# A change to a kernel

A Trainium2 kernel in raw Bass. Each change is traced through the code before it is run; then its result is given, and at the end why.

## The inputs

From the reference program:

~~~python
kernel_name = 'mk_conv_attn_hybrid_d2_conv_nchw512_r2_9337fd'
~~~

The reference program's inputs, by name, type and shape:

~~~text
x: float32 [4, 256, 32, 32]
L0_conv_gn_weight: float32 [256]
L0_conv_gn_bias: float32 [256]
L0_conv_qkv_w: float32 [768, 256]
L0_conv_qkv_b: float32 [768]
L0_conv_out_w: float32 [256, 256]
L0_conv_out_b: float32 [256]
L1_attn_qW1: float32 [256, 256]
L1_attn_qW2: float32 [256, 256]
L1_attn_kW1: float32 [256, 256]
L1_attn_kW2: float32 [256, 256]
L1_attn_vW1: float32 [256, 256]
L1_attn_vW2: float32 [256, 256]
L1_attn_aWq: float32 [256, 256]
L1_attn_aWk: float32 [256, 256]
L1_attn_aWv: float32 [256, 256]
L1_attn_Wout: float32 [256, 256]
L1_ffn_gate_w: float32 [256, 8]
L1_ffn_w1: float32 [8, 256, 1024]
L1_ffn_b1: float32 [8, 1024]
L1_ffn_w2: float32 [8, 1024, 256]
L1_ffn_b2: float32 [8, 256]
L1_ffn_ln_g: float32 [256]
L1_ffn_ln_b: float32 [256]
~~~

## The kernel

This version passes the check below. Parts that the changes do not touch are left out, as marked.

~~~python
from contextlib import ExitStack
import concourse.bass as bass
from concourse import mybir
P = 128
ALU = mybir.AluOpType
ACT = mybir.ActivationFunctionType
AXX = mybir.AxisListType.X
F32 = mybir.dt.float32
F32R = mybir.dt.float32r
I32 = mybir.dt.int32
PASSES = ((0, 0), (0, 1), (1, 0))
WQ, WK, Q1, K1, V1, AQ, AK, VO, QA, KA, VA, VB = range(12)
DIRECT = 7
def at(turn, per_turn, n):
    return turn * per_turn + n
def hybrid_block_kernel(nc, x, qT, kT, v_w, oT, qk_b, v_b, out_b, gn, W1, W2T, a_qk, a_vT, Wout,
                        gate_w, w1, b1, w2, b2, ln_g, ln_b, out):
    B, C, T = x.shape
    KC = C // P
    NT = T // P
    HALF = 512
    NH = T // HALF
    TOK = B * T
    TILES = TOK // P
    E = gate_w.shape[1]
    FF = w1.shape[2]
    FC = FF // P
    GROUP = C // 32
    STEP = 256
    SUB = STEP // P
    STEPS = TOK * 2 // STEP + E
    COLS = STEPS * SUB
    GN_EPS = LN_EPS = 1e-5
    SKIP = 2 * TOK
# ... lines 35 to 37 left out
    acc_d = nc.dram_tensor("acc_rows", (TOK, C), F32, kind="Internal").ap()
    xf_d = nc.dram_tensor("xf_rows", (TOK, C), F32, kind="Internal").ap()
    acc_t = acc_d.rearrange("(t p) c -> p t c", p=P)
    xf_t = xf_d.rearrange("(t p) c -> p t c", p=P)
    w1_d = w1.rearrange("e (k p) f -> e p k f", p=P)
    w2_d = w2.rearrange("e (f p) d -> e p f d", p=P)
    ctx = ExitStack()
    with ctx:
        def psum(name, cols):
            return ctx.enter_context(nc.psum_tensor(name, [P, cols], F32))
        def sem(name):
            return ctx.enter_context(nc.semaphore(name))
        def sb(name, shape, dt=F32, scope=ctx):
            return scope.enter_context(nc.sbuf_tensor(name, shape, dt))
        ps = psum("ps", 8 * 512)
        def bank(n, cols=512, count=1):
            return ps[:, n * 512:(n - 1 + count) * 512 + cols]
        ident = sb("ident", [P, P])
        before = sb("before", [P, P])
# ... lines 57 to 63 left out
        def bs(name, shape, dt=F32):
            return sb(name, shape, dt, batch_scope)
# ... lines 66 to 115 left out
        v32 = sb("v32", [P, NT, C], F32, here)
        vk = [sb(f"vk{i}", [P, 2, C], F32R, here) for i in range(2)]
        here.close()
        hold_r2 = sb("hold_r2", [P, 4096], F32, batch_scope)
        batch_scope.close()
        route_scope = ExitStack()
        def rs(name, shape, dt=F32):
            return sb(name, shape, dt, route_scope)
        expert_of = ctx.enter_context(nc.sbuf_tensor("expert_of", [P, STEPS], I32))
        gather_at = sb("gather_at", [P, COLS], I32)
        scatter_at = sb("scatter_at", [P, COLS], I32)
        slot_w = sb("slot_w", [P, COLS])
        top8 = rs("top8", [P, TILES, 8])
        top_i = rs("top_i", [P, TILES, 8], mybir.dt.uint32)
        top_f = rs("top_f", [P, TILES, 8])
        exps = rs("exps", [P, TILES, E])
        zsum = rs("zsum", [P, TILES])
        zinv = rs("zinv", [P, TILES])
        is_top = [rs(f"is_top{k}", [P, TILES, E]) for k in range(2)]
# ... lines 135 to 139 left out
        cnt_f = rs("cnt_f", [P, E])
        cnt_i = rs("cnt_i", [P, E], I32)
        cnt_s = rs("cnt_s", [P, E], I32)
        need = rs("need", [P, E])
        ends_t = [rs(f"ends{i}", [P, E]) for i in range(2)]
        base = rs("base", [P, E])
        past = rs("past", [P, STEPS, E])
        expert_f = rs("expert_f", [P, STEPS])
        slot_f = [rs(f"slot_f{k}", [P, TILES]) for k in range(2)]
        slot_i = [rs(f"slot_i{k}", [P, TILES], I32) for k in range(2)]
        lo_i = [rs(f"lo_i{k}", [P, TILES], I32) for k in range(2)]
        hi_i = [rs(f"hi_i{k}", [P, TILES], I32) for k in range(2)]
        lo_f = [rs(f"lo_f{k}", [P, TILES]) for k in range(2)]
        hi_f = [rs(f"hi_f{k}", [P, TILES]) for k in range(2)]
        number_i = rs("number_i", [P, TILES], I32)
        number = rs("number", [P, TILES])
        pick_lo = rs("pick_lo", [P, 4, P])
# ... lines 157 to 163 left out
        def es(name, shape, dt=F32):
            return sb(name, shape, dt, ex_scope)
        w1r = es("w1r", [P, 2, KC * FF])
        w2r = es("w2r", [P, 2, FC * C])
# ... lines 168 to 177 left out
        now_g = es("now_g", [P, 2, SUB], I32)
# ... lines 179 to 183 left out
        S = {}
        def signal(name):
            S[name] = sem(name)
            return S[name]
        pool_held = signal("pool_held")
# ... lines 189 to 247 left out
        tables = signal("tables")
        own_r = signal("own_r")
        w1_in = [signal(f"w1_in{n}") for n in range(2)]
        w2_in = [signal(f"w2_in{n}") for n in range(2)]
        b_in = [signal(f"b_in{n}") for n in range(2)]
        ws_act = signal("ws_act")
        ws_dve = signal("ws_dve")
        ws_pool = signal("ws_pool")
        g_in = [signal(f"g_in{n}") for n in range(2)]
        idx_g = signal("idx_g")
        idx_s = signal("idx_s")
        xt_mm = signal("xt_mm")
# ... lines 260 to 268 left out
        added = signal("added")
# ... lines 270 to 274 left out
        R = [("u", 0, 0, 0), ("u", 0, 0, 1), ("u", 1, 0, 0), ("u", 1, 0, 1),
# ... lines 276 to 280 left out
        RG = len(R)
        R_DVE = [sum(k != "v" for k, *_ in R[:g + 1]) for g in range(RG)]
        RD = R_DVE[-1]
        R_BANKS = (4, 5, 6, 7)
        block = ctx.enter_context(nc.Block())
        POWS = 1 + NT + 2
        PJ = 12
        def ends(eng, b, semaphores):
            for s in semaphores:
                eng.wait_ge(s, at(b, 1, 1))
        RAW_IN = 14 * 16
        ROW_IN = 9 * 16
        @block.sync
        def _(sp):
# ... lines 295 to 302 left out
            sp.dma_start(vb_col[:, :], v_b).then_inc(w_in, 16)
            with nc.allow_non_contiguous_dma(reason="rows read by every partition"):
                sp.dma_start(o_row[:, :], out_b.to_broadcast((P, C))).then_inc(w_in, 16)
                sp.dma_start(g_row[:, :], ln_g.to_broadcast((P, C))).then_inc(w_in, 16)
                sp.dma_start(b_row[:, :], ln_b.to_broadcast((P, C))).then_inc(w_in, 16)
            for k in range(KC):
                sp.dma_start(gate_sb[:, k, :], gate_w[k * P:(k + 1) * P, :]).then_inc(w_in, 16)
            sp.sem_inc(sp_end, 1)
            def image(b, last):
                sp.wait_ge(r_ready, at(b, 1, 1))
                sp.sem_inc(sp_held, 1)
                sp.dma_start(acc_t[:, bass.ds(b * NT, NT), :], tok[:, :, :]).then_inc(stored, 16)
                sp.wait_ge(xf_ready, at(b, 1, 1))
                sp.sem_inc(sp_held, 1)
                sp.dma_start(xf_t[:, bass.ds(b * NT, NT), :], xf[:, :, :]).then_inc(stored, 16)
                if not last:
                    sp.dma_start(xn[:, :, :], x_d[b + 1] if isinstance(b, int) else
                                 x_d[bass.ds(b + 1, 1)].rearrange("b p k t -> (b p) k t")
                                 ).then_inc(x_in, 16)
                sp.wait_ge(stored, at(b, 32, 32))
                sp.sem_inc(sp_end, 1)
            with sp.Fori(0, B - 1) as b:
                image(b, False)
            image(B - 1, True)
            sp.wait_ge(tables, 3)
            ends(sp, B, (pe_end, act_end, dve_end, pool_end))
            def expert_load(s, n, first):
                if not first:
                    sp.wait_ge(ws_act, at(s, 8, -8))
                    sp.sem_inc(sp_held, 1)
                    sp.wait_ge(ws_dve, at(s, 4, -4))
                    sp.sem_inc(sp_held, 1)
                    sp.wait_ge(ws_pool, at(s, 4, -4))
                    sp.sem_inc(sp_held, 1)
                e = sp.value_load(expert_of[0:1, bass.ds(s, 1)], min_val=0, max_val=E - 1)
                sp.dma_start(w1r[:, n, :].rearrange("p (k f) -> p k f", k=KC),
                             w1_d[bass.ds(e, 1)].rearrange("e p k f -> (e p) k f")).then_inc(w1_in[n], 16)
                sp.dma_start(w2r[:, n, :].rearrange("p (f c) -> p f c", f=FC),
                             w2_d[bass.ds(e, 1)].rearrange("e p f c -> (e p) f c")).then_inc(w2_in[n], 16)
                if not first:
                    sp.wait_ge(h_act, at(s, FC, -FC))
                    sp.sem_inc(sp_held, 1)
                    sp.wait_ge(y_dve, at(s, 1, -1))
                    sp.sem_inc(sp_held, 1)
                sp.dma_start(b1t[:, n, :], b1[bass.ds(e, 1)].rearrange("e p f -> (e p) f")
                             ).then_inc(b_in[n], 16)
                sp.dma_start(b2t[:, n, :], b2[bass.ds(e, 1), :].to_broadcast((P, C))).then_inc(b_in[n], 16)
            expert_load(0, 0, True)
            expert_load(1, 1, True)
            with sp.Fori(1, STEPS // 2) as i:
                for n in range(2):
                    expert_load(i * 2 + n, n, False)
            sp.wait_ge(added, STEPS * SUB * 16)
            ends(sp, B + 1, (pe_end, act_end, dve_end))
            G = TILES // 4
            for g in range(2):
                sp.dma_start(rows[:, g % 2, :, :], acc_t[:, 4 * g:4 * g + 4, :]).then_inc(r_in[g % 2], 16)
            def piece(g, n, more):
                sp.wait_ge(o_act, at(g, 1, 1))
                sp.wait_ge(o_dve, at(g, 1, 1))
                b = g // NH
                sp.dma_start(out_d[b, :, :, n * HALF:(n + 1) * HALF],
                             cols_out[:, n, :, :]).then_inc(o_out[n], 16)
                if more:
                    sp.dma_start(rows[:, n, :, :], acc_t[:, bass.ds((g + 2) * 4, 4), :]).then_inc(r_in[n], 16)
            for g in range(G):
                piece(g, g % 2, g + 2 < G)
# ... lines 370 to 372 left out
        def _(pool):
            g = nc.gpsimd
            made = [0]
            def make(ins):
                made[0] += 1
                ins.then_inc(c_made, 1)
# ... lines 379 to 382 left out
            make(g.iota(iota_i[:, :], pattern=[[1, P]], base=0, channel_multiplier=0))
            pool.wait_ge(c_made, made[0])
            make(g.affine_select(out=ident[:, :], in_=ident[:, :], compare_op=ALU.not_equal, fill=1.0,
                                 base=0, pattern=[[-1, P]], channel_multiplier=1))
# ... lines 387 to 389 left out
            make(g.affine_select(out=wide, in_=wide, compare_op=ALU.is_ge, fill=0.0,
                                 base=0, pattern=[[-GROUP, P // GROUP], [0, GROUP]], channel_multiplier=1))
            pool.wait_ge(c_made, made[0])
            make(g.affine_select(out=wide, in_=wide, compare_op=ALU.is_ge, fill=0.0, base=GROUP - 1,
                                 pattern=[[GROUP, P // GROUP], [0, GROUP]], channel_multiplier=-1))
            make(g.tensor_copy(iota[:, :], iota_i[:, :]))
            pool.sem_inc(pool_end, 1)
            assert made[0] == CONSTANTS
            def rsqrt(b, n, dst, src):
                pool.wait_ge(pow_in, at(b, POWS, n + 1))
                g.tensor_tensor(dst, src, minus_half[:, 0:src.shape[1]], ALU.pow).then_inc(pow_out, 1)
            with pool.Fori(0, B) as b:
                rsqrt(b, 0, gn_r[:, :], gn_var[:, :])
                for i in range(NT):
                    rsqrt(b, 1 + i, ln_r[:, i:i + 1], ln_eps[:, i:i + 1])
                for i in range(2):
                    rsqrt(b, 1 + NT + i, ln_r[:, :], ln_eps[:, :])
                pool.sem_inc(pool_end, 1)
            ends(pool, B, (pe_end, act_end, dve_end, sp_end))
            g.iota(number_i[:, :], pattern=[[P, TILES]], base=1, channel_multiplier=1).then_inc(num_done, 1)
            pool.wait_ge(num_done, 1)
            g.tensor_copy(number[:, :], number_i[:, :]).then_inc(num_done, 1)
            pool.wait_ge(tables, 3)
            def gather(s, n, first):
                g.tensor_copy(now_g[:, n, :], gather_at[:, bass.ds(s * SUB, SUB)]).then_inc(idx_g, 1)
                pool.wait_ge(idx_g, at(s, 1, 1))
                if not first:
                    pool.wait_ge(xt_mm, at(s, 1, -1))
                pool.sem_inc(pool_held, 1)
                for h in range(SUB):
                    g.indirect_dma_start(out=xg[:, n, h, :], out_offset=None, in_=xf_d,
                                         in_offset=bass.IndirectOffsetOnAxis(ap=now_g[:, n, h:h + 1], axis=0),
                                         bounds_check=TOK - 1, oob_is_err=True).then_inc(g_in[n], 16)
            def scatter(s, n):
                g.tensor_copy(now_s[:, n, :], scatter_at[:, bass.ds(s * SUB, SUB)]).then_inc(idx_s, 1)
                pool.wait_ge(idx_s, at(s, 1, 1))
                pool.wait_ge(y_act, at(s, 1, 1))
                pool.sem_inc(pool_held, 1)
                for h in range(SUB):
                    g.indirect_dma_start(out=acc_d, out_offset=bass.IndirectOffsetOnAxis(
                        ap=now_s[:, n, h:h + 1], axis=0), in_=y_w[:, n, h, :], in_offset=None,
                        bounds_check=TOK - 1, oob_is_err=False, compute_op=ALU.add).then_inc(added, 16)
                    pool.wait_ge(added, at(s, SUB * 16, (h + 1) * 16))
                    pool.sem_inc(pool_held, 1)
            def lo_pieces(s, n, u):
                pool.wait_ge(w2_in[n], at(u, 16, 16))
                if not (isinstance(s, int) and s < 2):
                    pool.wait_ge(y_mm, at(s, FC, -FC))
                for f in range(4, 8):
                    pool.wait_ge(ws_act, at(s, 8, f + 1))
                    c = slice((2 * (f - 4)) * C, (2 * (f - 4) + 2) * C)
                    g.tensor_tensor(w2s[n][1][:, :, :].rearrange("p f c -> p (f c)")[:, c], w2r[:, n, c],
                                    w2s[n][0][:, :, :].rearrange("p f c -> p (f c)")[:, c].bitcast(F32),
                                    ALU.subtract).then_inc(ws_pool, 1)
            gather(0, 0, True)
            gather(1, 1, True)
            lo_pieces(0, 0, 0)
            def steps(i, first, last):
                for n in range(2):
                    s = i * 2 + n
                    if not (last and n == 1):
                        lo_pieces(s + 1, 1 - n, (i if n == 0 else i + 1))
                    if not (first and n == 0):
                        scatter(s - 1, 1 - n)
                    if not last:
                        gather(s + 2, n, False)
            steps(0, True, False)
            with pool.Fori(1, STEPS // 2 - 1) as i:
                steps(i, False, False)
            steps(STEPS // 2 - 1, False, True)
            scatter(STEPS - 1, 1)
        @block.scalar
        def _(act):
            a = nc.scalar
            act.wait_ge(w_in, RAW_IN + ROW_IN - 16)
            flat_h = wh[:, :, :, :].rearrange("p w k c -> p w (k c)")
            a.mul(raw[:, 0, :], raw[:, 0, :], C ** -0.5).then_inc(w_hi, 1)
            a.mul(qk_bias[:, 0:KC], qk_bias[:, 0:KC], C ** -0.5).then_inc(w_hi, 1)
            act.wait_ge(w_hi, 1)
            a.copy(flat_h[:, 0:DIRECT, :], raw[:, 0:DIRECT, :]).then_inc(w_hi, 1)
            for n, w in enumerate((VO, QA, KA, VA)):
                act.wait_ge(w_fold, n + 1)
                if w == VA:
                    a.copy(raw_vo[:, :], bank(n)).then_inc(vo_ready, 1)
                a.copy(flat_h[:, w, :], bank(n)).then_inc(w_hi, 1)
            act.wait_ge(w_fold, 5)
            a.copy(flat_h[:, VB, :], bank(4)).then_inc(w_hi, 1)
            act.sem_inc(act_end, 1)
            def image(b):
                def w(s, per, n):
                    act.wait_ge(s, at(b, per, n))
                ends(act, b, (pe_end, dve_end, sp_end))
                for k in range(KC):
                    w(xn_done, KC, k + 1)
# ... lines 484 to 495 left out
                def exp1(i):
                    w(s_max, NT, i + 1)
                    if i >= 2:
                        w(pt_mm, NT, i - 1)
                    a.activation(prob[:, i % 2, :], bank(2 * (i % 2), count=2), ACT.Exp,
                                 bias=neg_max[:, i:i + 1], accum_out=row_sum[:, i:i + 1]).then_inc(p_exp, 1)
                def hi1(i):
                    w(pt_mm, NT, i + 1)
                    if i >= 1:
                        w(av_mm, NT, i)
                    a.copy(pr[0][:, 0, :], bank(4, count=2)).then_inc(pt_hi, 1)
                def hi_tn(h):
                    w(tn_mm, 2, h + 1)
                    a.copy(xs[0][:, :, h * HALF:(h + 1) * HALF],
                           bank(2 * h, count=2).rearrange("p (k t) -> p k t", k=KC)).then_inc(tn_hi, 1)
# ... lines 511 to 519 left out
                for gi, (kind, o, n, m) in enumerate(R):
# ... lines 521 to 524 left out
                    if kind == "u":
# ... lines 526 to 529 left out
                        n_u += 1
                    elif kind == "p":
                        a.copy((qs, ks)[o][0][:, m, n * HALF:(n + 1) * HALF], src).then_inc(r_act, 1)
                    else:
                        a.copy(v32[:, 2 * n:2 * n + 2, :].rearrange("p j c -> p (j c)"), src).then_inc(r_act, 1)
                def exp2(i):
                    w(s2_max, NT, i + 1)
                    if i >= 2:
                        w(p2_lo, NT, i - 1)
                    a.activation(prob[:, i % 2, :], bank(2 * (i % 2), count=2), ACT.Exp,
                                 bias=neg_max[:, i:i + 1], accum_out=row_sum[:, i:i + 1]).then_inc(p2_exp, 1)
                def hi2(i):
                    w(p2_exp, NT, i + 1)
                    if i >= 2:
                        w(av2_mm, NT, i - 1)
                    a.copy(pr[0][:, i % 2, :], prob[:, i % 2, :]).then_inc(p2_hi, 1)
# ... lines 546 to 548 left out
                for h in range(2):
                    w(xf_mm, 2, h + 1)
                    a.copy(xfT[:, :, h * HALF:(h + 1) * HALF],
                           bank(2 * h, count=2).rearrange("p (k t) -> p k t", k=KC)).then_inc(xf_col, 1)
                act.sem_inc(act_end, 1)
            with act.Fori(0, B) as b:
                image(b)
            act.wait_ge(top_done, 2)
            a.activation(exps[:, :, :], scratch[:, :, :], ACT.Exp).then_inc(exp_done, 1)
            act.wait_ge(tables, 3)
            def w_piece(s, n, u, f):
                first = isinstance(s, int) and s < 2
                if f < 4:
                    if f == 0:
                        act.wait_ge(w1_in[n], at(u, 16, 16))
                        if not first:
                            act.wait_ge(h_mm, at(s, FC, -FC))
                    dst = w1s[n][0][:, :, :].rearrange("p k f -> p (k f)")
                    src = w1r
                else:
                    if f == 4:
                        act.wait_ge(w2_in[n], at(u, 16, 16))
                        if not first:
                            act.wait_ge(y_mm, at(s, FC, -FC))
                    dst = w2s[n][0][:, :, :].rearrange("p f c -> p (f c)")
                    src = w2r
                c = slice((f % 4) * 512, (f % 4 + 1) * 512)
                a.copy(dst[:, c], src[:, n, c]).then_inc(ws_act, 1)
            def x_hi(s, n):
                act.wait_ge(xt_mm, at(s, 1, 1))
                a.copy(xt[n][0][:, :, :].rearrange("p k t -> p (k t)"), bank(6)).then_inc(xt_hi, 1)
            for f in range(8):
                w_piece(0, 0, 0, f)
            x_hi(0, 0)
            def steps(i, first, last):
                for n in range(2):
                    s = i * 2 + n
                    act.wait_ge(b_in[n], at(i, 32, 32))
                    for f in range(FC):
                        gi = n * FC + f
                        act.wait_ge(h_mm, at(i, 2 * FC, gi + 1))
                        if not (first and gi < 4):
                            act.wait_ge(h_lo, at(i, 2 * FC, gi - 3))
                        a.activation(h32[:, gi % 4, :], bank(gi % 4, STEP), ACT.Gelu,
                                     bias=b1t[:, n, f:f + 1]).then_inc(h_act, 1)
                        if not (last and n == 1):
                            w_piece(s + 1, 1 - n, (i if n == 0 else i + 1), f)
                            if f == 4:
                                x_hi(s + 1, 1 - n)
                        if f == 3 and not (first and n == 0):
                            y_scale(s - 1, 1 - n, first)
            def y_scale(s, n, first):
                act.wait_ge(y_dve, at(s, 1, 1))
                if not first:
                    act.wait_ge(added, at(s, SUB * 16, -SUB * 16))
                for h in range(SUB):
                    ins = a.activation(y_w[:, n, h, :], y_b[:, h, :], ACT.Copy,
                                       scale=slot_w[:, bass.ds(s * SUB + h, 1)])
                ins.then_inc(y_act, 1)
            steps(0, True, False)
            with act.Fori(1, STEPS // 2 - 1) as i:
                steps(i, False, False)
            steps(STEPS // 2 - 1, False, True)
            y_scale(STEPS - 1, 1, False)
            act.sem_inc(act_end, 1)
            for gi in range(TILES // 4):
                act.wait_ge(o_mm, gi + 1)
                if gi >= 2:
                    act.wait_ge(o_out[gi % 2], gi // 2 * 16)
                a.copy(cols_out[:, gi % 2, 0, :], bank(2 * (gi % 2))).then_inc(o_act, 1)
        def route(dve, v):
            done = [0]
            def step(ins):
                done[0] += 1
                ins.then_inc(own_r, 1)
            def settle():
                dve.wait_ge(own_r, done[0])
            def wide(a):
                return a.unsqueeze(2).to_broadcast((P, TILES, E))
# ... lines 628 to 681 left out
            step(v.tensor_tensor(base[:, :], ends_t[es_][:, :], need[:, :], ALU.subtract))
            settle()
            step(v.tensor_scalar(base[:, :], base[:, :], float(STEP), None, ALU.mult))
            step(v.tensor_tensor(past[:, :, :], iota[:, 0:STEPS].unsqueeze(2).to_broadcast((P, STEPS, E)),
                                 ends_t[es_][:, :].unsqueeze(1).to_broadcast((P, STEPS, E)), ALU.is_ge))
            settle()
            step(v.tensor_reduce(expert_f[:, :], past[:, :, :], AXX, ALU.add))
            settle()
            v.tensor_scalar(expert_of[:, :], expert_f[:, :], float(E - 1), None, ALU.min).then_inc(tables, 1)
            rank = bank(0, TILES * E).rearrange("p (t e) -> p t e", e=E)
            step(v.tensor_tensor(slot_all[:, :, :], rank, prefix[src][:, :, :], ALU.add))
            settle()
            step(v.tensor_tensor(slot_all[:, :, :], slot_all[:, :, :],
                                 base[:, :].unsqueeze(1).to_broadcast((P, TILES, E)), ALU.add))
            for k in range(2):
                settle()
                step(v.tensor_tensor(scratch[:, :, :], slot_all[:, :, :], is_top[k][:, :, :], ALU.mult))
                settle()
                step(v.tensor_reduce(slot_f[k][:, :], scratch[:, :, :], AXX, ALU.add))
# ... lines 701 to 719 left out
            dve.wait_ge(pick_mm, 2 * TILES)
            v.tensor_copy(slot_w[:, :], bank(2)[:, COLS:2 * COLS]).then_inc(tables, 1)
            step(v.tensor_scalar(at_f[:, :], bank(2)[:, 0:COLS], -1.0, None, ALU.add))
            settle()
            step(v.tensor_scalar(gather_at[:, :], at_f[:, :], 0.0, None, ALU.max))
            step(v.tensor_scalar(at_m[:, :], at_f[:, :], 0.0, float(SKIP), ALU.is_lt, ALU.mult))
            settle()
            v.tensor_tensor(scatter_at[:, :], at_f[:, :], at_m[:, :], ALU.add).then_inc(tables, 1)
        @block.vector
        def _(dve):
# ... lines 730 to 732 left out
            def step(ins):
                count[0] += 1
                ins.then_inc(own, 1)
            def settle():
                dve.wait_ge(own, count[0] if turn[0] is None else at(turn[0], OWN_B, OWN_P + count[0]))
            def settle_aggr():
                settle()
                v.memset(spare[:, :], 0.0)
# ... lines 741 to 760 left out
            def image(b):
                turn[0] = b
                def w(s, per, n):
                    dve.wait_ge(s, at(b, per, n))
# ... lines 765 to 812 left out
                def max1(i):
                    w(s_mm, NT, i + 1)
                    v.tensor_reduce(neg_max[:, i:i + 1], bank(2 * (i % 2), count=2), AXX, ALU.max,
                                    negate=True).then_inc(s_max, 1)
                def lo1(i):
                    w(pt_mm, NT, i + 1)
                    step(v.tensor_tensor(x_row[:, i % 2, :], bank(6 + i % 2)[:, C:2 * C], o_row[:, :], ALU.add))
                    step(v.reciprocal(row_inv[:, i:i + 1], row_sum[:, i:i + 1]))
                    w(pt_hi, NT, i + 1)
                    v.tensor_tensor(pr[1][:, 0, :], bank(4, count=2), pr[0][:, 0, :].bitcast(F32),
                                    ALU.subtract).then_inc(pt_lo, 1)
                def out1(i):
                    w(av_mm, NT, i + 1)
                    settle()
                    v.scalar_tensor_tensor(tok[:, i, :], bank(6 + i % 2)[:, 0:C], row_inv[:, i:i + 1],
                                           x_row[:, i % 2, :], ALU.mult, ALU.add).then_inc(t_done, 1)
                    w(t_done, NT, i + 1)
                    step(v.bn_stats(ln_bn[:, i, :], tok[:, i, :]))
                    settle_aggr()
                    step(v.bn_aggr(ln_mv[:, i, :], ln_bn[:, i, :]))
                    settle()
                    v.tensor_scalar(ln_eps[:, i:i + 1], ln_mv[:, i, 1:2], LN_EPS, None,
                                    ALU.add).then_inc(pow_in, 1)
                def norm1(i):
                    w(pow_out, POWS, i + 2)
                    v.tensor_scalar(tn[:, i, :], tok[:, i, :], ln_mv[:, i, 0:1], ln_r[:, i:i + 1],
                                    ALU.subtract, ALU.mult).then_inc(tn_tok, 1)
                def lo_tn(h):
                    w(tn_hi, 2, h + 1)
                    c = slice(h * HALF, (h + 1) * HALF)
                    v.tensor_tensor(xs[1][:, :, c], bank(2 * h, count=2).rearrange("p (k t) -> p k t", k=KC),
                                    xs[0][:, :, c].bitcast(F32), ALU.subtract).then_inc(tn_lo, 1)
# ... lines 845 to 876 left out
                def max2(i):
                    w(s2_mm, NT, i + 1)
                    v.tensor_reduce(neg_max[:, i:i + 1], bank(2 * (i % 2), count=2), AXX, ALU.max,
                                    negate=True).then_inc(s2_max, 1)
                def lo2(i):
                    w(p2_hi, NT, i + 1)
                    if i >= 2:
                        w(av2_mm, NT, i - 1)
                    v.tensor_tensor(pr[1][:, i % 2, :], prob[:, i % 2, :], pr[0][:, i % 2, :].bitcast(F32),
                                    ALU.subtract).then_inc(p2_lo, 1)
                def values2(i):
                    w(p2_exp, NT, i + 1)
                    if i >= 2:
                        w(av2_mm, NT, i - 1)
                    step(v.reciprocal(row_inv[:, i:i + 1], row_sum[:, i:i + 1]))
                    settle()
                    step(v.tensor_scalar(vk[0][:, i % 2, :], v32[:, i, :], row_inv[:, i:i + 1], None, ALU.mult))
                    settle()
                    v.scalar_tensor_tensor(vk[1][:, i % 2, :], v32[:, i, :], row_inv[:, i:i + 1],
                                           vk[0][:, i % 2, :].bitcast(F32), ALU.mult,
                                           ALU.subtract).then_inc(v2_done, 1)
# ... lines 898 to 941 left out
            route(dve, v)
            def w_piece(s, n, u, f):
                first = isinstance(s, int) and s < 2
                if f == 0:
                    dve.wait_ge(w1_in[n], at(u, 16, 16))
                    if not first:
                        dve.wait_ge(h_mm, at(s, FC, -FC))
                dve.wait_ge(ws_act, at(s, 8, f + 1))
                c = slice(f * 512, (f + 1) * 512)
                v.tensor_tensor(w1s[n][1][:, :, :].rearrange("p k f -> p (k f)")[:, c], w1r[:, n, c],
                                w1s[n][0][:, :, :].rearrange("p k f -> p (k f)")[:, c].bitcast(F32),
                                ALU.subtract).then_inc(ws_dve, 1)
            def x_lo(s, n):
                dve.wait_ge(xt_hi, at(s, 1, 1))
                v.tensor_tensor(xt[n][1][:, :, :].rearrange("p k t -> p (k t)"), bank(6),
                                xt[n][0][:, :, :].rearrange("p k t -> p (k t)").bitcast(F32),
                                ALU.subtract).then_inc(xt_lo, 1)
            def y_bias(s, n, first):
                dve.wait_ge(y_mm, at(s, FC, FC))
                if not first:
                    dve.wait_ge(y_act, at(s, 1, 0))
                ins = v.tensor_tensor(y_b[:, :, :], bank(4 + n).rearrange("p (h c) -> p h c", h=SUB),
                                      b2t[:, n:n + 1, :].to_broadcast((P, SUB, C)), ALU.add)
                ins.then_inc(y_dve, 1)
            for f in range(4):
                w_piece(0, 0, 0, f)
            x_lo(0, 0)
            def steps(i, first, last):
                for n in range(2):
                    s = i * 2 + n
                    for f in range(FC):
                        gi = n * FC + f
                        dve.wait_ge(h_act, at(i, 2 * FC, gi + 1))
                        if not (first and n == 0):
                            dve.wait_ge(y_mm, at(i, 2 * FC, gi + 1 - FC))
                        v.tensor_copy(hs[0][:, f, :], h32[:, gi % 4, :]).then_inc(h_hi, 1)
                        dve.wait_ge(h_hi, at(i, 2 * FC, gi + 1))
                        v.tensor_tensor(hs[1][:, f, :], h32[:, gi % 4, :], hs[0][:, f, :].bitcast(F32),
                                        ALU.subtract).then_inc(h_lo, 1)
                        if f == 2 and not (first and n == 0):
                            y_bias(s - 1, 1 - n, first)
                        if not (last and n == 1):
                            if f < 4:
                                w_piece(s + 1, 1 - n, (i if n == 0 else i + 1), f)
                            if f == 4:
                                x_lo(s + 1, 1 - n)
            steps(0, True, False)
            with dve.Fori(1, STEPS // 2 - 1) as i:
                steps(i, False, False)
            steps(STEPS // 2 - 1, False, True)
            y_bias(STEPS - 1, 1, False)
            dve.sem_inc(dve_end, 1)
            for gi in range(TILES // 4):
                dve.wait_ge(o_mm, gi + 1)
                if gi >= 2:
# ... lines 997 to 999 left out
        def _(pe):
            t = nc.tensor
            def three(out, left, right, first=True, last=True, **more):
                for n, (l, r) in enumerate(PASSES):
                    ins = t.matmul(out, left[l], right[r], start=first and n == 0, stop=last and n == 2, **more)
                return ins
            def weight(slot, k, m):
                return [w[:, slot, k, m * P:(m + 1) * P] for w in (wh, wl)]
            def weight_row(slot, k):
                return [w[:, slot, k, :] for w in (wh, wl)]
            def fold(n, left, right):
                for m in range(KC):
                    for k in range(KC):
                        ins = t.matmul(bank(n)[:, m * C:(m + 1) * C], left[:, k * C + m * P:k * C + (m + 1) * P],
                                       right[:, k * C:(k + 1) * C], start=(k == 0), stop=(k == KC - 1))
                ins.then_inc(w_fold, 1)
            pe.wait_ge(w_in, RAW_IN + ROW_IN - 16)
            fold(0, raw[:, 7, :], raw[:, 8, :])
            fold(1, raw[:, 9, :], raw[:, 5, :])
            fold(2, raw[:, 10, :], raw[:, 6, :])
            fold(3, raw[:, 12, :], raw[:, 13, :])
            pe.wait_ge(vo_ready, 1)
            fold(4, raw[:, 11, :], raw_vo[:, :])
            pe.wait_ge(vb_ready, KC)
            for k in range(KC):
                ins = t.matmul(bank(5, C), vb_wide[:, k, :], raw[:, 8, k * C:(k + 1) * C],
                               start=(k == 0), stop=(k == KC - 1))
            ins.then_inc(w_fold, 1)
            pe.wait_ge(c_made, CONSTANTS)
            pe.wait_ge(w_lo, 6)
            pe.sem_inc(pe_end, 1)
            def image(b):
                def w(s, per, n):
                    pe.wait_ge(s, at(b, per, n))
                ends(pe, b, (act_end, dve_end))
                w(gn_stat, 2, 1)
                t.matmul(bank(7)[:, 0:2 * KC], same_group[:, :], gn_mv[:, :, :].rearrange("p k s -> p (k s)"),
                         start=True, stop=True).then_inc(gn_mm, 1)
                w(gn_stat, 2, 2)
                t.matmul(bank(7)[:, 8:8 + KC], same_group[:, :], gn_d2[:, :],
                         start=True, stop=True).then_inc(gn_mm, 1)
                w(xn_lo, KC, KC)
                for gi in range(PJ):
# ... lines 1043 to 1058 left out
                def scores(i, rows_of, cols_of, signal_):
                    for n in range(NH):
                        for k in range(KC):
                            ins = three(bank(2 * (i % 2) + n), [a[:, k, i * P:(i + 1) * P] for a in rows_of],
                                        [a[:, k, n * HALF:(n + 1) * HALF] for a in cols_of], k == 0, k == KC - 1)
                    ins.then_inc(signal_, 1)
# ... lines 1065 to 1077 left out
                def mix1(i):
                    w(pt_lo, NT, i + 1)
                    for j in range(NT):
                        ins = three(bank(6 + i % 2)[:, 0:C], [a[:, 0, j * P:(j + 1) * P] for a in pr],
                                    [a[:, j, :] for a in vs], j == 0, j == NT - 1)
                    ins.then_inc(av_mm, 1)
                def turn_tn(h):
                    w(tn_tok, NT, 4 * h + 4)
                    for k in range(KC):
                        for j in range(4):
                            ins = t.transpose(bank(2 * h + k)[:, j * P:(j + 1) * P],
                                              tn[:, 4 * h + j, k * P:(k + 1) * P], ident[:, :])
                    ins.then_inc(tn_mm, 1)
# ... lines 1091 to 1138 left out
                def mix2(i):
                    w(p2_lo, NT, i + 1)
                    w(v2_done, NT, i + 1)
                    if i == 0:
                        w(r_act, RG, RG)
                        w(r_dve, RD, RD)
                    for j in range(NT):
                        ins = three(bank(4 + j // 2)[:, j % 2 * C:(j % 2 + 1) * C],
                                    [a[:, i % 2, j * P:(j + 1) * P] for a in pr],
                                    [a[:, i % 2, :] for a in vk], i == 0 and j % 2 == 0, i == NT - 1,
                                    skip_group_check=True)
                    ins.then_inc(av2_mm, 1)
# ... lines 1151 to 1171 left out
                ins.then_inc(g_mm, 1)
                pe.sem_inc(pe_end, 1)
            with pe.Fori(0, B) as b:
                image(b)
            pe.wait_ge(top_done, 3)
            flat = either[:, :, :].rearrange("p t e -> p (t e)")
            t.matmul(bank(0, TILES * E), before[:, :], flat, start=True, stop=True)
            t.matmul(bank(1, TILES * E), ones[:, :], flat, start=True, stop=True).then_inc(rank_mm, 1)
            for j in range(2 * TILES):
                pe.wait_ge(pick_done, j + 1)
                t.matmul(bank(2, 2 * COLS), pick_lo[:, j % 4, :],
                         pick_hi[:, j % 4, :, :].rearrange("p a c -> p (a c)"),
                         start=(j == 0), stop=(j == 2 * TILES - 1)).then_inc(pick_mm, 1)
            pe.wait_ge(tables, 3)
            def x_turn(s, n, u):
                pe.wait_ge(g_in[n], at(u, SUB * 16, SUB * 16))
                if not (isinstance(s, int) and s == 0):
                    pe.wait_ge(xt_lo, at(s, 1, 0))
                for k in range(KC):
                    for h in range(SUB):
                        ins = t.transpose(bank(6)[:, k * STEP + h * P:k * STEP + (h + 1) * P],
                                          xg[:, n, h, k * P:(k + 1) * P], ident[:, :])
                ins.then_inc(xt_mm, 1)
            def first_product(i, s, n, f, new):
                gi = n * FC + f
                if f == 0:
                    pe.wait_ge(xt_lo, at(s, 1, 1))
                    pe.wait_ge(ws_dve, at(s, 4, 4))
                if not (new and gi < 4):
                    pe.wait_ge(h_act, at(i, 2 * FC, gi - 3))
                for k in range(KC):
                    ins = three(bank(gi % 4, STEP), [a[:, k, f * P:(f + 1) * P] for a in w1s[n % 2]],
                                [a[:, k, :] for a in xt[n % 2]], k == 0, k == KC - 1)
                ins.then_inc(h_mm, 1)
            def second_product(i, s, n, f, new):
                gi = n * FC + f
                pe.wait_ge(h_lo, at(i, 2 * FC, gi + 1))
                if f == 0:
                    pe.wait_ge(ws_act, at(s, 8, 8))
                    pe.wait_ge(ws_pool, at(s, 4, 4))
                    if not new:
                        pe.wait_ge(y_dve, at(s, 1, -1))
                for h in range(SUB):
                    ins = three(bank(4 + n)[:, h * C:(h + 1) * C], [a[:, f, h * P:(h + 1) * P] for a in hs],
                                [a[:, f, :] for a in w2s[n]], f == 0 and h == 0, f == FC - 1,
                                skip_group_check=True)
                ins.then_inc(y_mm, 1)
            AHEAD = 2
            x_turn(0, 0, 0)
            for f in range(AHEAD):
                first_product(0, 0, 0, f, True)
            def steps(i, first, last):
                for gi in range(2 * FC):
                    n, f = gi // FC, gi % FC
                    s = i * 2 + n
                    if f == 3 and not (last and n == 1):
                        x_turn(s + 1, 1 - n, (i if n == 0 else i + 1))
                    ahead = gi + AHEAD
                    if not (last and ahead >= 2 * FC):
                        na, fa = ahead // FC, ahead % FC
                        first_product(i, i * 2 + na, na, fa, first)
                    second_product(i, s, n, f, first)
            steps(0, True, False)
            with pe.Fori(1, STEPS // 2 - 1) as i:
                steps(i, False, False)
            steps(STEPS // 2 - 1, False, True)
            pe.sem_inc(pe_end, 1)
            for gi in range(TILES // 4):
                pe.wait_ge(r_in[gi % 2], (gi // 2 + 1) * 16)
                if gi == 0:
                    ends(pe, B + 1, (act_end, dve_end))
                if gi >= 2:
                    pe.wait_ge(o_act, gi - 1)
                    pe.wait_ge(o_dve, gi - 1)
                for k in range(KC):
                    for j in range(4):
# ... lines 1248 to 1250 left out
CONSTANTS = 10
OWN_P = 1
OWN_B = 123
def kernel(**inputs):
# ... lines 1255 to 1259 left out
    B, C, H, W = x.shape
    def chunks(v):
        return v.reshape(-1, P).T
    qkv_w, qkv_b = a["L0_conv_qkv_w"], a["L0_conv_qkv_b"]
    E, F = a["L1_ffn_b1"].shape
# ... lines 1265 to 1281 left out
    for name, v in args.items():
        v = np.ascontiguousarray(v)
        arrays[f"in_{name}"] = v
        aps[name] = nc.dram_tensor(f"in_{name}", v.shape, mybir.dt.from_np(v.dtype), kind="ExternalInput").ap()
    aps["out"] = nc.dram_tensor("out_tokens", (B, C, H * W), F32, kind="ExternalOutput").ap()
# ... lines 1287 to 1290 left out
~~~

## The check

Each version is built for the chip and then run in the instruction-level simulator with its race detector on. The run must end, and the outputs must be finite and agree with the reference within bounds. A version can fail by a data race, a semaphore race, a deadlock, NaN or inf, wrong values, a read of memory that it has not written, or a refusal by the build. The simulator fills memory that was never written with NaN and refuses most reads of bytes that still belong to an earlier tile.

## Change 1, to the kernel above

~~~diff
--- before.py
+++ after.py
@@ -122,6 +122,7 @@
         def rs(name, shape, dt=F32):
             return sb(name, shape, dt, route_scope)
         expert_of = ctx.enter_context(nc.sbuf_tensor("expert_of", [P, STEPS], I32))
+        fresh = ctx.enter_context(nc.sbuf_tensor("fresh", [P, STEPS], I32))
         gather_at = sb("gather_at", [P, COLS], I32)
         scatter_at = sb("scatter_at", [P, COLS], I32)
         slot_w = sb("slot_w", [P, COLS])
@@ -324,7 +325,7 @@
             with sp.Fori(0, B - 1) as b:
                 image(b, False)
             image(B - 1, True)
-            sp.wait_ge(tables, 3)
+            sp.wait_ge(tables, 4)
             ends(sp, B, (pe_end, act_end, dve_end, pool_end))
             def expert_load(s, n, first):
                 if not first:
@@ -335,10 +336,19 @@
                     sp.wait_ge(ws_pool, at(s, 4, -4))
                     sp.sem_inc(sp_held, 1)
                 e = sp.value_load(expert_of[0:1, bass.ds(s, 1)], min_val=0, max_val=E - 1)
-                sp.dma_start(w1r[:, n, :].rearrange("p (k f) -> p k f", k=KC),
-                             w1_d[bass.ds(e, 1)].rearrange("e p k f -> (e p) k f")).then_inc(w1_in[n], 16)
-                sp.dma_start(w2r[:, n, :].rearrange("p (f c) -> p f c", f=FC),
-                             w2_d[bass.ds(e, 1)].rearrange("e p f c -> (e p) f c")).then_inc(w2_in[n], 16)
+                def weights():
+                    sp.dma_start(w1r[:, n, :].rearrange("p (k f) -> p k f", k=KC),
+                                 w1_d[bass.ds(e, 1)].rearrange("e p k f -> (e p) k f")).then_inc(w1_in[n], 16)
+                    sp.dma_start(w2r[:, n, :].rearrange("p (f c) -> p f c", f=FC),
+                                 w2_d[bass.ds(e, 1)].rearrange("e p f c -> (e p) f c")).then_inc(w2_in[n], 16)
+                if first:
+                    weights()
+                else:
+                    with sp.If(sp.value_load(fresh[0:1, bass.ds(s, 1)], min_val=0, max_val=1) == 1):
+                        weights()
+                    with sp.Else():
+                        sp.sem_inc(w1_in[n], 16)
+                        sp.sem_inc(w2_in[n], 16)
                 if not first:
                     sp.wait_ge(h_act, at(s, FC, -FC))
                     sp.sem_inc(sp_held, 1)
@@ -409,7 +419,7 @@
             g.iota(number_i[:, :], pattern=[[P, TILES]], base=1, channel_multiplier=1).then_inc(num_done, 1)
             pool.wait_ge(num_done, 1)
             g.tensor_copy(number[:, :], number_i[:, :]).then_inc(num_done, 1)
-            pool.wait_ge(tables, 3)
+            pool.wait_ge(tables, 4)
             def gather(s, n, first):
                 g.tensor_copy(now_g[:, n, :], gather_at[:, bass.ds(s * SUB, SUB)]).then_inc(idx_g, 1)
                 pool.wait_ge(idx_g, at(s, 1, 1))
@@ -420,18 +430,26 @@
                     g.indirect_dma_start(out=xg[:, n, h, :], out_offset=None, in_=xf_d,
                                          in_offset=bass.IndirectOffsetOnAxis(ap=now_g[:, n, h:h + 1], axis=0),
                                          bounds_check=TOK - 1, oob_is_err=True).then_inc(g_in[n], 16)
-            def scatter(s, n):
+            def scatter(s, n, first):
                 g.tensor_copy(now_s[:, n, :], scatter_at[:, bass.ds(s * SUB, SUB)]).then_inc(idx_s, 1)
                 pool.wait_ge(idx_s, at(s, 1, 1))
                 pool.wait_ge(y_act, at(s, 1, 1))
+                if not first:
+                    pool.wait_ge(added, at(s, SUB * 16, 0))
                 pool.sem_inc(pool_held, 1)
                 for h in range(SUB):
                     g.indirect_dma_start(out=acc_d, out_offset=bass.IndirectOffsetOnAxis(
                         ap=now_s[:, n, h:h + 1], axis=0), in_=y_w[:, n, h, :], in_offset=None,
                         bounds_check=TOK - 1, oob_is_err=False, compute_op=ALU.add).then_inc(added, 16)
-                    pool.wait_ge(added, at(s, SUB * 16, (h + 1) * 16))
-                    pool.sem_inc(pool_held, 1)
             def lo_pieces(s, n, u):
+                if isinstance(s, int) and s < 2:
+                    split_w2(s, n, u)
+                    return
+                with pool.If(pool.value_load(fresh[0:1, bass.ds(s, 1)], min_val=0, max_val=1) == 1):
+                    split_w2(s, n, u)
+                with pool.Else():
+                    pool.sem_inc(ws_pool, 4)
+            def split_w2(s, n, u):
                 pool.wait_ge(w2_in[n], at(u, 16, 16))
                 if not (isinstance(s, int) and s < 2):
                     pool.wait_ge(y_mm, at(s, FC, -FC))
@@ -447,17 +465,17 @@
             def steps(i, first, last):
                 for n in range(2):
                     s = i * 2 + n
+                    if not last:
+                        gather(s + 2, n, False)
+                    if not (first and n == 0):
+                        scatter(s - 1, 1 - n, first)
                     if not (last and n == 1):
                         lo_pieces(s + 1, 1 - n, (i if n == 0 else i + 1))
-                    if not (first and n == 0):
-                        scatter(s - 1, 1 - n)
-                    if not last:
-                        gather(s + 2, n, False)
             steps(0, True, False)
             with pool.Fori(1, STEPS // 2 - 1) as i:
                 steps(i, False, False)
             steps(STEPS // 2 - 1, False, True)
-            scatter(STEPS - 1, 1)
+            scatter(STEPS - 1, 1, False)
         @block.scalar
         def _(act):
             a = nc.scalar
@@ -555,7 +573,7 @@
                 image(b)
             act.wait_ge(top_done, 2)
             a.activation(exps[:, :, :], scratch[:, :, :], ACT.Exp).then_inc(exp_done, 1)
-            act.wait_ge(tables, 3)
+            act.wait_ge(tables, 4)
             def w_piece(s, n, u, f):
                 first = isinstance(s, int) and s < 2
                 if f < 4:
@@ -584,6 +602,19 @@
                 for n in range(2):
                     s = i * 2 + n
                     act.wait_ge(b_in[n], at(i, 32, 32))
+                    if last and n == 1:
+                        chunks(i, n, first, last, False)
+                    elif first and n == 0:
+                        chunks(i, n, first, last, True)
+                    else:
+                        with act.If(act.value_load(fresh[0:1, bass.ds(s + 1, 1)], min_val=0, max_val=1) == 1):
+                            chunks(i, n, first, last, True)
+                        with act.Else():
+                            act.sem_inc(ws_act, 8)
+                            chunks(i, n, first, last, False)
+            def chunks(i, n, first, last, split):
+                if True:
+                    s = i * 2 + n
                     for f in range(FC):
                         gi = n * FC + f
                         act.wait_ge(h_mm, at(i, 2 * FC, gi + 1))
@@ -591,10 +622,10 @@
                             act.wait_ge(h_lo, at(i, 2 * FC, gi - 3))
                         a.activation(h32[:, gi % 4, :], bank(gi % 4, STEP), ACT.Gelu,
                                      bias=b1t[:, n, f:f + 1]).then_inc(h_act, 1)
-                        if not (last and n == 1):
+                        if split:
                             w_piece(s + 1, 1 - n, (i if n == 0 else i + 1), f)
-                            if f == 4:
-                                x_hi(s + 1, 1 - n)
+                        if f == 4 and not (last and n == 1):
+                            x_hi(s + 1, 1 - n)
                         if f == 3 and not (first and n == 0):
                             y_scale(s - 1, 1 - n, first)
             def y_scale(s, n, first):
@@ -688,6 +719,9 @@
             step(v.tensor_reduce(expert_f[:, :], past[:, :, :], AXX, ALU.add))
             settle()
             v.tensor_scalar(expert_of[:, :], expert_f[:, :], float(E - 1), None, ALU.min).then_inc(tables, 1)
+            dve.wait_ge(tables, 1)
+            v.tensor_tensor(fresh[:, 2:STEPS], expert_of[:, 2:STEPS], expert_of[:, 0:STEPS - 2],
+                            ALU.not_equal).then_inc(tables, 1)
             rank = bank(0, TILES * E).rearrange("p (t e) -> p t e", e=E)
             step(v.tensor_tensor(slot_all[:, :, :], rank, prefix[src][:, :, :], ALU.add))
             settle()
@@ -969,6 +1003,19 @@
             def steps(i, first, last):
                 for n in range(2):
                     s = i * 2 + n
+                    if last and n == 1:
+                        chunks(i, n, first, last, False)
+                    elif first and n == 0:
+                        chunks(i, n, first, last, True)
+                    else:
+                        with dve.If(dve.value_load(fresh[0:1, bass.ds(s + 1, 1)], min_val=0, max_val=1) == 1):
+                            chunks(i, n, first, last, True)
+                        with dve.Else():
+                            dve.sem_inc(ws_dve, 4)
+                            chunks(i, n, first, last, False)
+            def chunks(i, n, first, last, split):
+                if True:
+                    s = i * 2 + n
                     for f in range(FC):
                         gi = n * FC + f
                         dve.wait_ge(h_act, at(i, 2 * FC, gi + 1))
@@ -980,11 +1027,10 @@
                                         ALU.subtract).then_inc(h_lo, 1)
                         if f == 2 and not (first and n == 0):
                             y_bias(s - 1, 1 - n, first)
-                        if not (last and n == 1):
-                            if f < 4:
-                                w_piece(s + 1, 1 - n, (i if n == 0 else i + 1), f)
-                            if f == 4:
-                                x_lo(s + 1, 1 - n)
+                        if split and f < 4:
+                            w_piece(s + 1, 1 - n, (i if n == 0 else i + 1), f)
+                        if f == 4 and not (last and n == 1):
+                            x_lo(s + 1, 1 - n)
             steps(0, True, False)
             with dve.Fori(1, STEPS // 2 - 1) as i:
                 steps(i, False, False)
@@ -1182,7 +1228,7 @@
                 t.matmul(bank(2, 2 * COLS), pick_lo[:, j % 4, :],
                          pick_hi[:, j % 4, :, :].rearrange("p a c -> p (a c)"),
                          start=(j == 0), stop=(j == 2 * TILES - 1)).then_inc(pick_mm, 1)
-            pe.wait_ge(tables, 3)
+            pe.wait_ge(tables, 4)
             def x_turn(s, n, u):
                 pe.wait_ge(g_in[n], at(u, SUB * 16, SUB * 16))
                 if not (isinstance(s, int) and s == 0):
@@ -1206,9 +1252,10 @@
             def second_product(i, s, n, f, new):
                 gi = n * FC + f
                 pe.wait_ge(h_lo, at(i, 2 * FC, gi + 1))
+                if f % 2 == 0:
+                    pe.wait_ge(ws_act, at(s, 8, 5 + f // 2))
+                    pe.wait_ge(ws_pool, at(s, 4, 1 + f // 2))
                 if f == 0:
-                    pe.wait_ge(ws_act, at(s, 8, 8))
-                    pe.wait_ge(ws_pool, at(s, 4, 4))
                     if not new:
                         pe.wait_ge(y_dve, at(s, 1, -1))
                 for h in range(SUB):
~~~

### Trace

1. The hunks, in order.
- New SBUF tensor `fresh`, `[P, STEPS]` int32, in `ctx` beside `expert_of`.
- SP: `tables` wait 3 to 4. The `w1r`/`w2r` loads go under `If(fresh[s] == 1)`; `Else` adds 16 to `w1_in[n]` and `w2_in[n]`.
- Pool: `tables` wait 4. `scatter` loses its per-DMA wait on `added` and gains one at its head. `lo_pieces` branches on `fresh`, with `sem_inc(ws_pool, 4)` in `Else`. The order in `steps` becomes gather, scatter, lo_pieces.
- ACT: `tables` wait 4. `chunks` is placed in a branch on `fresh[s+1]`, with `sem_inc(ws_act, 8)` in `Else`.
- DVE: `fresh` is computed and increments `tables`; the same branch has `sem_inc(ws_dve, 4)`.
- PE: `tables` wait 4. `second_product` waits on `ws_act`/`ws_pool` piece by piece.

2. Is `fresh` written before it is read? `v.tensor_tensor(fresh[:, 2:STEPS], ...)` covers columns 2 to STEPS-1. SP and Pool read it at s >= 2. ACT and DVE first read at i=0, n=1, column s+1 = 2; the last read is at n=0 of the last trip, column STEPS-1. The input `expert_of` is guarded by `dve.wait_ge(tables, 1)`. `tables` gets expert_of, fresh, slot_w, scatter_at: four increments, all from DVE, and SP, Pool, ACT and PE wait for 4. Both operands and output are SBUF int32 with the same start partition, and expert numbers are small, so the compare is exact. Closed.

3. Are the right weights kept when a load is skipped? `fresh[s]` compares s with s-2, the last user of slot n. `w1s[n]` and `w2s[n]` are written only by the split of that slot. With experts A A A A B B, steps 2 and 3 skip, 4 and 5 load. When s=4 loads after s=2 skipped, `w1r[:, 0]` was last read by the split of step 0. Values are right if the splits are complete.

4. Load counters. For slot 0: step 0 DMA gives `w1_in[0]` 16, step 2 skip gives 32, step 4 DMA gives 48. A fresh split of step 4 has u=2 and waits 48. Step 2's direct increment comes after SP's `ws_act >= 8`, and the split of step 0 began only after `w1_in[0] >= 16`. No shortage of counts.

5. The scatter. Are the two accumulating DMAs of one step in conflict? The Trainium skill's DMA page warns that an accumulate beside another access of the same bytes loses a write. Within one step all 256 slots belong to one expert, and a token's two choices are intended to be different experts, so h=0 and h=1 should name distinct rows; padding is out of bounds through SKIP. The code that forms the slots is partly left out. Across steps, `pool.wait_ge(added, at(s, SUB * 16, 0))` gives 32 before scatter(1) and 64 before scatter(2), a full count. scatter(0) has `first` true and has no predecessor. Whether the detector tracks rows or the whole of `acc_d` is not shown. A residual risk remains here.

6. Does `y_scale` still protect `y_w`? For s=2 it waits `added >= 32`: both DMAs of step 0. Step 1's DMAs cannot add before 32 is reached, because of the new head wait. That closes it.

7. Does Pool's new order deadlock? At s=1: gather(3) needs `xt_mm >= 2`, made by x_turn(1) in PE's step 0. scatter(0) needs `y_act >= 1`, which needs y_bias(0) at DVE f=2 and y_scale(0) at ACT f=3 of step 1; PE reaches these with weights of step 1 already split. lo_pieces(2) follows and is needed by PE's second product of step 2. A middle s repeats this. No cycle.

8. PE's piecewise waits. C=256, so one 512-column piece holds two f rows. f=0 needs `ws_act >= 8s+5`, `ws_pool >= 4s+1`; f=2 needs 8s+6 and 4s+2; f=6 needs 8s+8 and 4s+4. Row pairs match pieces 4 to 7. Counts are right, provided the increments come in order.

9. Do they? DVE first. The last `w_piece` of a step is at f=3, followed by f=4 to 7, each with `dve.wait_ge(h_hi, ...)` on a later DVE instruction. DVE is strict FIFO, so `dve.sem_inc(ws_dve, 4)` comes after all older `ws_dve` increments. Closed by that wait.

10. Pool. Between one `lo_pieces` and the next `sem_inc(ws_pool, 4)` stand gather's `tensor_copy` and `pool.wait_ge(idx_g, ...)` while not `last`, and scatter's `idx_s` wait. Those complete after the earlier tensor_tensor on each core's queue, which gives reasonable order.

11. ACT. With `split` true, the last instruction of `chunks` is `w_piece(s + 1, 1 - n, ..., 7)`, whose `a.copy(...).then_inc(ws_act, 1)` fires at completion. Next come `act.wait_ge(b_in[n], ...)`, `value_load`, the branch, and `act.sem_inc(ws_act, 8)`. `b_in` comes from an SP DMA, and nothing there waits for the copy. The Trainium skill (PSUM page, engine versus sequencer instructions) states that a sequencer-only semaphore operation waits for prior instructions to be dispatched, not completed.

12. Numbers. After step 0's chunks, `ws_act` should be 16: eight for step 0, eight for step 1. If piece 7 of step 1 is pending it is 15. If `fresh[2]` is 0, the direct increment makes it 23. PE's wait for step 1 at f=6 is `ws_act >= 16`; Pool's lo_pieces(1) at f=7 also waits 16; SP's for s=3 is `8*3-8 = 16`. All can be met by the direct increment while the copy of piece 7 is in flight. Pool could then read `w2s[1][0]` columns 1536 to 2047 before they are written.

13. Is that branch taken? Tokens are sorted by expert in 256-row steps, so an expert with at least three steps gives `fresh` 0 after a split. Trailing steps clamp to E-1 as well. It is likely in the first expert and would recur after each change of expert. Does any later line close it? `act.wait_ge(h_mm, ...)` stands after the `sem_inc`, not before. Nothing printed closes it.

14. Weighing. Table, slots, counts, deadlock and `y_w` close. The two concurrent accumulates depend on how rows are tracked, and come later than the first ACT branch. The fault met first would be `act.sem_inc(ws_act, 8)`, unordered with ACT's own pending increment, so waits at 16 can be satisfied by different increments. Its data consequence on `w2s` would follow from it. The forecast is a semaphore race, with some chance that the sequencer increment is treated as ordered.

Verdict before the run: it fails with a semaphore race (chance of passing: 27 in 100).

### Result

The version failed with a data race.

~~~text
RaceCondition: Single-core race (core 0)
WRITE(now_g) without proper synchronization with prior op READ(now_g) that updates g_in0 to 16, but this WRITE only waited on g_in0 >= 0.
Prior Instruction I-430 :  PL DMACopy out=[dt.float32@xg_set:[[1024, 128], [1, 256]]] in=[dt.float32@xf_rows_set:[[256, 4096], [1, 256]], dt.int32@now_g_set:[[4, 128], [1, 1]], R[Pool_val_4095_428]] queue=qPoolDynamic mode=Copy oob_is_err=True cce_op=AluOpType.bypass single_packet=False ant_dge_precooked=False  update:S[g_in0]+=16
Current Instruction I-452 :  PL TensorCopy out=[dt.int32@now_g_set:[[4, 128], [1, 2]]] in=[dt.int32@gather_at_set+4:[[80, 128], [1, 2]]]  update:S[idx_g]++1
~~~

## Trying a fix

I-430 is the h=0 DMA of gather(0): it reads now_g[:, 0, 0:1] and raises g_in0 to 16. I-452 is gather(2)'s tensor_copy, which rewrites now_g[:, 0, :] knowing only g_in0 >= 0. Formerly lo_pieces(1) came first; its ws_act waits followed h_mm and x_turn(0), hence g_in0 >= 32. Moving gather ahead in Pool's steps removed that order, since gather waits on xt_mm only after the copy. A repair must put the wait before the write: xt_mm >= s - 1 follows PE's wait on g_in[n], so the new order can stay. now_s needs no such move: scatter(s - 1) already waited out scatter(s - 2). The same kind of missing order stands at the direct split increments (step 11); each gets a wait for its own semaphore's earlier counts.

~~~diff
--- before.py
+++ after.py
@@ -422,8 +422,8 @@
             pool.wait_ge(tables, 4)
             def gather(s, n, first):
+                if not first:
+                    pool.wait_ge(xt_mm, at(s, 1, -1))
                 g.tensor_copy(now_g[:, n, :], gather_at[:, bass.ds(s * SUB, SUB)]).then_inc(idx_g, 1)
                 pool.wait_ge(idx_g, at(s, 1, 1))
-                if not first:
-                    pool.wait_ge(xt_mm, at(s, 1, -1))
                 pool.sem_inc(pool_held, 1)
                 for h in range(SUB):
@@ -449,4 +449,5 @@
                     split_w2(s, n, u)
                 with pool.Else():
+                    pool.wait_ge(ws_pool, at(s, 4, 0))
                     pool.sem_inc(ws_pool, 4)
             def split_w2(s, n, u):
@@ -611,4 +612,5 @@
                             chunks(i, n, first, last, True)
                         with act.Else():
+                            act.wait_ge(ws_act, at(s, 8, 8))
                             act.sem_inc(ws_act, 8)
                             chunks(i, n, first, last, False)
@@ -1012,4 +1014,5 @@
                             chunks(i, n, first, last, True)
                         with dve.Else():
+                            dve.wait_ge(ws_dve, at(s, 4, 4))
                             dve.sem_inc(ws_dve, 4)
                             chunks(i, n, first, last, False)
~~~

gather(2) now copies only after xt_mm >= 1, which PE raises after g_in0 >= 32, so both index reads are over. The three added waits ask for exactly the counts of earlier steps, 8s+8, 4s+4 and 4s, all raised by the same engine before, so no deadlock follows. The main risk is a fault that the first one hid: scatter's two accumulating DMAs are in flight together, and if the detector takes all of acc_rows as their footprint it reports them, distinct rows or not. Chance of passing: 42 in 100.

The patched version passed the check.

The run confirms that the reordered queue passes with the index copy behind `xt_mm`; the patched version was not run on a chip. The patch cures the fault and keeps the change's order. The moved wait gives up only the copy's freedom to run before `xt_mm`; each added wait also holds its engine until its own earlier split increments have arrived. The overlapping accumulates, feared in the forecast, were accepted by the check; that their rows are distinct rests on lines that are left out. The three added split-counter waits were never tested alone, so the run does not prove that any of them was needed. The try was too broad in seeing a missing order at all the direct split increments: as steps 9 and 10 found, the `h_hi` wait on DVE and the `idx_g` and `idx_s` waits on Pool already follow the older split instructions. Only ACT's increment lacked such a wait in the printed code.

## Why change 1 failed

The deciding rule, which the message puts as "proper synchronization", is that the overwrite must be ordered after the reader's completion; here a wait placed after the overwrite protects only `xg`. In the passing kernel the copy stood behind the pieces of the next step's split, so PE's first transpose already lay before it.

Harm on a chip is unclear: the Trainium skill's GPSIMD page says Pool instructions do not hold the Q7 cores together, and the code does not show when the indices are read.

The trace in hindsight. Step 7 visited the place and stopped short; what it says about deadlock holds. It wrote that "gather(3) needs `xt_mm >= 2`" and tested the new order only for deadlock. It never asked what `g.tensor_copy(now_g[:, n, :], ...)`, three lines before that wait, overwrites. Listing the waits between `gather(0, 0, True)` and `gather(2, 0, False)` would have shown none that follows from `g_in[0]`: they are on `idx_g`, `w2_in[0]` and `ws_act` up to 8, and ACT makes those eight increments before `x_hi(0, 0)`.

Step 6 made exactly this reuse check for `y_w`; no step made it for `now_g`.

Steps 11 to 13 found `act.sem_inc(ws_act, 8)` unordered with ACT's pending piece 7. The argument fits the code and the skill's rule on sequencer instructions, but that fault was not the one reported, and no run tested it alone. The patched version removes it with `act.wait_ge(ws_act, at(s, 8, 8))`. Step 14 ranked it first, though Pool's copy comes at the very start of `steps(0, True, False)`. The two accumulates that steps 5 and 14 left open passed the check in the patched version.

To carry over. When a change moves work that overwrites a reused buffer earlier in a queue, check every buffer that it rewrites, a gather's index buffer as well as its data buffer: find the wait before each overwrite that follows from the earlier reader's completion. A wait placed after the overwrite, or one that left with the old order, does not count.
